# A change to a kernel

A Trainium2 kernel in raw Bass. Each change is traced through the code before it is run; then its result is given, and at the end why.

## The inputs

The reference program's inputs, by name, type and shape:

~~~text
x: float32 [8, 1024, 512]
ctx_1024: float32 [8, 1024, 512]
mask_Bx1x1xS2_bf1: bool [8, 1, 1, 1024]
L0_xattn_Wq: float32 [512, 512]
L0_xattn_Wk: float32 [512, 512]
L0_xattn_Wv: float32 [512, 512]
L0_xattn_Wo: float32 [512, 512]
L0_ffn_W_r: float32 [512, 512]
L0_ffn_W_k: float32 [512, 512]
L0_ffn_W_v: float32 [512, 512]
L0_ffn_mu_r: float32 [512]
L0_ffn_mu_k: float32 [512]
~~~

## The kernel

This version passes the check below. Parts that the changes do not touch are left out, as marked.

~~~python
from contextlib import ExitStack
import concourse.bass as bass
from concourse import mybir
from concourse.alu_op_type import AluOpType as ALU
F32 = mybir.dt.float32
F32R = mybir.dt.float32r
U8 = mybir.dt.uint8
ACT = mybir.ActivationFunctionType
B, L, D = 8, 1024, 512
H, DH = 16, 32
P = 128
C = D // P
BLK = 512
NB = L // BLK
TT = BLK // P
HG = P // DH
G = H // HG
QT = L // P
KC = L // P
NG = B * G
STACK = 3 * DH + 1
EPS = 1e-5
SCALE = float(1.0 / DH ** 0.5)
MASKED = float(2.0 ** 120)
# ... lines 25 to 36 left out
def prepare_weights(nc, tag, weights, halves, ident, identity_made, first, mask=None, mask_rows=None):
    with ExitStack() as ctx:
        nat = [ctx.enter_context(nc.sbuf_tensor(f"{tag}_nat{k}", [P, C, D], F32)) for k in range(len(weights))]
        banks = [ctx.enter_context(nc.psum_tensor(f"{tag}_bank{k}", [P, D], F32)) for k in range(4)]
        loaded = [ctx.enter_context(nc.semaphore(f"{tag}_loaded{k}")) for k in range(len(weights))]
        transposed = ctx.enter_context(nc.semaphore(f"{tag}_transposed"))
        high_made = ctx.enter_context(nc.semaphore(f"{tag}_high"))
        low_made = ctx.enter_context(nc.semaphore(f"{tag}_low"))
        if mask is not None:
            mask_in = ctx.enter_context(nc.sbuf_tensor("mask_in", [B, L], U8))
            mask_row = ctx.enter_context(nc.sbuf_tensor("mask_row", [B, L], F32R))
            mask_loaded = ctx.enter_context(nc.semaphore("mask_loaded"))
            mask_made = ctx.enter_context(nc.semaphore("mask_made"))
            mask_stored = ctx.enter_context(nc.semaphore("mask_stored"))
        block = ctx.enter_context(nc.Block())
        @block.sync
        def _(sp):
            for k, w in enumerate(weights):
                sp.dma_start(nat[k][:], w.rearrange("(o p) c -> p o c", p=P)).then_inc(loaded[k], 16)
            if mask is not None:
                sp.dma_start(mask_in[:], mask.rearrange("b x y k -> (b x y) k")).then_inc(mask_loaded, 16)
                sp.wait_ge(mask_made, 1)
                for g in range(G):
                    sp.dma_start(mask_rows.rearrange("(b g) k -> g b k", g=G)[g],
                                 mask_row[:].bitcast(F32)).then_inc(mask_stored, 16)
                sp.wait_ge(mask_stored, 16 * G)
        @block.gpsimd
        def _(pool):
            if first:
                make_identity(nc, ident, identity_made)
        @block.tensor
        def _(pe):
            pe.wait_ge(identity_made, 2)
            for k in range(len(weights)):
                pe.wait_ge(loaded[k], 16)
                for c in range(C):
                    n = k * C + c
                    if n >= 4:
                        pe.wait_ge(low_made, n - 3)
                    for o in range(C):
                        last = nc.tensor.transpose(banks[n % 4][:, o * P:(o + 1) * P],
                                                   nat[k][:, o, c * P:(c + 1) * P], ident[:])
                    last.then_inc(transposed, 1)
        @block.scalar
        def _(act):
            for k in range(len(weights)):
                for c in range(C):
                    n = k * C + c
                    act.wait_ge(transposed, n + 1)
                    nc.scalar.activation(halves[k][0][:, c, :], banks[n % 4][:], ACT.Copy).then_inc(high_made, 1)
        @block.vector
        def _(dve):
            for k in range(len(weights)):
                for c in range(C):
                    n = k * C + c
                    dve.wait_ge(high_made, n + 1)
                    nc.vector.tensor_tensor(halves[k][1][:, c, :], banks[n % 4][:],
                                            halves[k][0][:, c, :].bitcast(F32), ALU.subtract).then_inc(low_made, 1)
            if mask is not None:
                dve.wait_ge(mask_loaded, 16)
                nc.vector.tensor_scalar(mask_row[:], mask_in[:], MASKED, -MASKED, ALU.mult, ALU.add).then_inc(mask_made, 1)
def project(nc, x, ctx_in, wq, wk, wv, ident, q_half, k_half, v_rows, q_scale=SCALE):
    with ExitStack() as ctx:
        def sb(name, shape, dt=F32):
            return ctx.enter_context(nc.sbuf_tensor("a_" + name, shape, dt))
        def sem(name):
            return ctx.enter_context(nc.semaphore("a_" + name))
# ... lines 104 to 115 left out
        t_bank = [ctx.enter_context(nc.psum_tensor(f"a_t{k}", [P, BLK], F32)) for k in range(2)]
        p_bank = [ctx.enter_context(nc.psum_tensor(f"a_p{k}", [P, BLK], F32)) for k in range(6)]
        x_loaded = [sem(f"x_loaded{j}") for j in range(NB)]
        c_loaded = [sem(f"c_loaded{j}") for j in range(NB)]
        PB = 3 * C
# ... lines 121 to 139 left out
        def _(sp):
            def load_x(i, j):
                sp.dma_start(x_in[j][:], x[i, j * BLK:(j + 1) * BLK, :].rearrange("(t p) c -> p t c", p=P)
                             ).then_inc(x_loaded[j], 16)
            def load_c(i, j):
                sp.dma_start(c_in[j][:], ctx_in[i, j * BLK:(j + 1) * BLK, :].rearrange("(t p) c -> p t c", p=P)
                             ).then_inc(c_loaded[j], 16)
            def store(i, j):
                n = NB * i + j
                for first, out, half, stored in ((0, q_out, q_half, q_stored), (C, k_out, k_half, k_stored)):
                    sp.wait_ge(bank_free, n * PB + (6 + first + C))
                    for s in range(2):
                        sp.dma_start(half[s][i, :, :, j * BLK:(j + 1) * BLK], out[s][:].bitcast(F32)
                                     ).then_inc(stored, 16)
                sp.wait_ge(bank_free, n * PB + (6 + PB))
                for g in range(G):
                    sp.dma_start(v_rows[i, g, :, j * TT:(j + 1) * TT, :], v_out[:, :, g * P:(g + 1) * P]
                                 ).then_inc(v_stored, 16)
            for j in range(NB):
                load_x(0, j)
                load_c(0, j)
            with sp.Fori(0, B - 1) as i:
                for j in range(NB):
                    sp.wait_ge(c_turned, (NB * i + j) * C + C)
                    load_c(i + 1, j)
                    sp.wait_ge(x_turned, (NB * i + j) * C + C)
                    load_x(i + 1, j)
                    store(i, j)
            for j in range(NB):
                store(B - 1, j)
            sp.wait_ge(q_stored, 32 * (NB * B + 1))
            sp.wait_ge(k_stored, 32 * (NB * B + 1))
            sp.wait_ge(v_stored, 16 * G * (NB * B + 1))
        @block.tensor
        def _(pe):
            def turn(src, i, j, before, turned):
                for c in range(C):
                    pe.wait_ge(t_free, (NB * i + j) * 2 * C + (before + c + 1))
                    for tt in range(TT):
                        last = nc.tensor.transpose(t_bank[c % 2][:, tt * P:(tt + 1) * P],
                                                   src[:, tt, c * P:(c + 1) * P], ident[:])
                    last.then_inc(turned, 1)
            def turn_x(i, j):
                pe.wait_ge(normalised, (NB * i + j) + 1)
                turn(x_in[j], i, j, 0, x_turned)
            def turn_c(i, j):
                pe.wait_ge(c_loaded[j], i * 16 + 16)
                turn(c_in[j], i, j, C, c_turned)
            def stage(i, j, ahead):
                n = NB * i + j
                turn_c(i, j)
                for first, w, src in ((0, wq, xT), (C, wk, cT)):
                    pe.wait_ge(t_free, n * 2 * C + (2 + C + first))
                    for o in range(C):
                        pe.wait_ge(bank_free, n * PB + (first + o + 1))
                        products(nc, p_bank[(first + o) % 6][:], lambda s, c: w[s][:, c, o * P:(o + 1) * P],
                                 lambda s, c: src[s][:, c, :]).then_inc(projected, 1)
                if ahead:
                    turn_x(*ahead)
                for tt in range(TT):
                    pe.wait_ge(bank_free, n * PB + (2 * C + tt + 1))
                    products(nc, p_bank[(2 * C + tt) % 6][:], lambda s, c: cT[s][:, c, tt * P:(tt + 1) * P],
                             lambda s, c: wv[s][:, c, :]).then_inc(projected, 1)
            turn_x(0, 0)
            with pe.Fori(0, B - 1) as i:
                stage(i, 0, (i, 1))
                stage(i, 1, (i + 1, 0))
            stage(B - 1, 0, (B - 1, 1))
            stage(B - 1, 1, None)
        @block.gpsimd
        def _(pool):
            nc.gpsimd.memset(power[:], -0.5).then_inc(power_made, 1)
            pool.wait_ge(power_made, 1)
            with pool.Fori(0, NB * B) as n:
                pool.wait_ge(variance_made, n + 1)
                nc.gpsimd.tensor_tensor(rstd[:], variance[:], power[:], ALU.pow).then_inc(rstd_made, 1)
        @block.scalar
        def _(act):
            act.sem_inc(q_stored, 32)
            act.sem_inc(k_stored, 32)
            def split_high(i, j, dst, turned):
                for c in range(C):
                    act.wait_ge(turned, (NB * i + j) * C + (c + 1))
                    nc.scalar.activation(dst[:, c, :], t_bank[c % 2][:], ACT.Copy).then_inc(turned_high, 1)
            def stage(i, j, ahead):
                n = NB * i + j
                split_high(i, j, cT[0], c_turned)
                for out, stored, first, scale in ((q_out, q_stored, 0, SCALE), (k_out, k_stored, C, 1.0)):
                    act.wait_ge(stored, n * 32 + 32)
                    for o in range(C):
                        act.wait_ge(projected, n * PB + (first + o + 1))
                        nc.scalar.activation(out[0][:, o, :], p_bank[(first + o) % 6][:], ACT.Copy, scale=scale
                                             ).then_inc(out_high, 1)
                if ahead:
                    split_high(*ahead, xT[0], x_turned)
            split_high(0, 0, xT[0], x_turned)
            with act.Fori(0, B - 1) as i:
                stage(i, 0, (i, 1))
                stage(i, 1, (i + 1, 0))
            stage(B - 1, 0, (B - 1, 1))
            stage(B - 1, 1, None)
        @block.vector
        def _(dve):
# ... lines 243 to 245 left out
            def moments_of(i, j):
# ... lines 247 to 256 left out
                dve.wait_ge(moments_made, n + 1)
                nc.vector.tensor_scalar(variance[:], moments[:, :, 1], EPS, None, ALU.add).then_inc(variance_made, 1)
            def normalise(i, j):
                dve.wait_ge(rstd_made, (NB * i + j) + 1)
# ... lines 261 to 264 left out
            def split_low(i, j, before, dst):
                for c in range(C):
                    dve.wait_ge(turned_high, (NB * i + j) * 2 * C + (before + c + 1))
                    nc.vector.tensor_tensor(dst[1][:, c, :], t_bank[c % 2][:], dst[0][:, c, :].bitcast(F32),
                                            ALU.subtract).then_inc(t_free, 1)
            def stage(i, j, ahead):
                n = NB * i + j
# ... lines 272 to 296 left out
def attend(nc, q_half, k_half, v_rows, mask_rows, inverse_rows, ident, attended):
    with ExitStack() as ctx:
        def sb(name, shape, dt=F32):
            return ctx.enter_context(nc.sbuf_tensor("b_" + name, shape, dt))
        def sem(name):
            return ctx.enter_context(nc.semaphore("b_" + name))
        U = KC * HG
        HALVES = 2 * HG * QT
        M0, M1, TURN = 3, 28, 28
        SUMS, INVERT, DIVIDE = 4, 12, TURN
        RING = 4
        ADDED = 6
        A = HG * (ADDED - 1)
        W = HG * L // P
        q_stack = [sb(f"q_stack{p}", [STACK + 2, HG, L], F32R) for p in range(2)]
        k_stack = [sb(f"k_stack{p}", [STACK + 2, HG, L], F32R) for p in range(2)]
        v_in = [sb(f"v_in{p}", [P, KC, P]) for p in range(2)]
        prob = [sb(f"prob{k}", [P, HG, L]) for k in range(RING)]
        acc = [sb(f"acc{p}", [P, HG, L]) for p in range(2)]
        neg_max = sb("neg_max", [P, HG * QT, 2])
        neg_row_max = sb("neg_row_max", [P, HG * QT])
        max_half = [sb(f"max_half{s}", [HG * QT, P], F32R) for s in range(2)]
        ones_block = sb("ones_block", [P, DH])
        sums = sb("sums", [P, L])
        sums_in = sb("sums_in", [P, W])
        inverse = sb("inverse", [P, W])
        inverse_wide = sb("inverse_wide", [P, L])
        raw = sb("raw", [P, L])
        result = [sb(f"result{p}", [P, L]) for p in range(2)]
        m_bank = [ctx.enter_context(nc.psum_tensor(f"b_m{k}", [P, BLK], F32)) for k in range(2)]
        score = [ctx.enter_context(nc.psum_tensor(f"b_score{k}", [P, L], F32)) for k in range(2)]
        out_bank = ctx.enter_context(nc.psum_tensor("b_out", [P, L], F32))
        ones_made = sem("ones_made")
        ones_set = sem("ones_set")
        block_made = sem("block_made")
        head_loaded = [[sem(f"head_loaded{p}_{h}") for h in range(HG)] for p in range(2)]
        v_loaded = [sem(f"v_loaded{p}") for p in range(2)]
        m_filled = sem("m_filled")
        m_free = sem("m_free")
        row_max_made = sem("row_max_made")
        max_high = sem("max_high")
        max_set = sem("max_set")
        scored = sem("scored")
        exp_made = sem("exp_made")
        gathered = sem("gathered")
        pool_added = sem("pool_added")
        sums_moved = sem("sums_moved")
        inverse_made = sem("inverse_made")
        inverse_stored = sem("inverse_stored")
        inverse_loaded = sem("inverse_loaded")
# ... lines 347 to 350 left out
        def uses(first, last):
            found = []
            for u in range(U):
                if not last and M0 <= u < M1:
                    found += [(u, "half", n) for n in range(HALVES * (u - M0) // (M1 - M0), HALVES * (u - M0 + 1) // (M1 - M0))]
                if not first and u in (SUMS, SUMS + 1):
                    found.append((u, "sums", u - SUMS))
                if not last and u == TURN:
                    found.append((u, "turn", 0))
            return found
        START = [(0, "half", n) for n in range(HALVES)] + [(0, "turn", 0)]
        FIRST, MIDDLE, LAST, END = uses(True, False), uses(False, False), uses(False, True), [
            (0, "sums", 0), (0, "sums", 1)]
        def used(g, plan):
            if plan is START:
                return 0
            if plan is FIRST:
                return len(START)
            before = len(START) + len(FIRST) - len(MIDDLE)
            return g * len(MIDDLE) + (before + (len(LAST) - len(MIDDLE) if plan is END else 0))
        def slot(p, plan, n):
            g = 2 - p if plan is MIDDLE else NG - 1 if plan is LAST else NG if plan is END else 0
            return (used(g, plan) + n) % 2
        def read(g, plan, kind):
            return used(g, plan) + (2 + max(n for n, use in enumerate(plan) if use[1] == kind) + 1)
        def filled(g, plan, kind):
            return read(g, plan, kind) - 2
        def groups(eng, group):
            group(0, 0, FIRST)
            with eng.Fori(0, NG // 2 - 1) as i:
                group(i * 2 + 1, 1, MIDDLE)
                group(i * 2 + 2, 0, MIDDLE)
            group(NG - 1, 1, LAST)
        LOADS = 7
        @block.sync
        def _(sp):
            def load_head(g, p, h):
                done = head_loaded[p][h]
                for stack, half, order in ((q_stack, q_half, (0, 0, 1)), (k_stack, k_half, (0, 1, 0))):
                    for r, s in enumerate(order):
                        sp.dma_start(stack[p][r * DH:(r + 1) * DH, h, :].bitcast(F32), half[s][g, h * DH:(h + 1) * DH, :]
                                     ).then_inc(done, 16)
                sp.dma_start(k_stack[p][STACK - 1:STACK, h, :].bitcast(F32), mask_rows[g].rearrange("(a k) -> a k", a=1)
                             ).then_inc(done, 16)
            def load_v(g, p):
                sp.dma_start(v_in[p][:], v_rows[g]).then_inc(v_loaded[p], 16)
            def set_maxima(g, p, plan):
                sp.wait_ge(m_free, read(g if plan is START else g - 1, plan, "turn"))
                for s in range(2):
                    sp.dma_start(q_stack[p][STACK + s:STACK + s + 1, :, :].bitcast(F32), max_half[s][:].bitcast(F32)
                                 ).then_inc(max_set, 16)
            def spread_inverse(g, plan):
                sp.wait_ge(m_free, read(g + 1, plan, "sums"))
                for h in range(HG):
                    sp.dma_start(sums_in[h * DH:(h + 1) * DH, :], sums[h * DH:h * DH + 1, :]).then_inc(sums_moved, 16)
                sp.wait_ge(inverse_made, g + 1)
                sp.dma_start(inverse_rows[g].rearrange("h (a w) -> (h a) w", w=W), inverse[:]).then_inc(inverse_stored, 16)
                sp.wait_ge(inverse_stored, g * 16 + 16)
                sp.wait_ge(divided, g + 1)
                for h in range(HG):
                    sp.dma_start(inverse_wide[h * DH:(h + 1) * DH, :],
                                 inverse_rows[g, h:h + 1, :].broadcast_to([DH, L])).then_inc(inverse_loaded, 16)
            def store(g, p):
                sp.wait_ge(divided, g + 2)
                sp.dma_start(attended[g], result[p][:]).then_inc(stored[p], 16)
            def group(g, p, plan):
                if plan is not FIRST:
                    if plan is MIDDLE:
                        sp.wait_ge(scored, g * U)
                        for h in range(HG):
                            load_head(g + 1, 1 - p, h)
                        sp.wait_ge(gathered, g * (2 * KC) + 2 * RING)
                        load_v(g + 1, 1 - p)
                    spread_inverse(g - 1, plan)
                if plan is not LAST:
                    set_maxima(g + 1, 1 - p, plan)
                if plan is not FIRST:
                    store(g - 1, 1 - p)
            sp.wait_ge(ones_made, 1)
            for p in range(2):
                for stack, first, rows in ((q_stack, STACK - 1, 1), (k_stack, STACK, 2)):
                    sp.dma_start(stack[p][first:first + rows, :, :].bitcast(F32),
                                 prob[0][0:rows, :, :]).then_inc(ones_set, 16)
            for p in range(2):
                for h in range(HG):
                    load_head(p, p, h)
                load_v(p, p)
            set_maxima(0, 0, START)
            groups(sp, group)
            spread_inverse(NG - 1, END)
            store(NG - 1, 1)
            for p in range(2):
                sp.wait_ge(stored[p], 16 * (NG // 2 + 1))
        @block.tensor
        def _(pe):
            def unit(g, p, u):
                if u == 0:
                    pe.wait_ge(max_set, g * 32 + 32)
                h, kc = u % HG, u // HG
                for half in range(2):
                    last = nc.tensor.matmul(score[u % 2][:, half * BLK:(half + 1) * BLK], k_stack[p][:, h, kc * P:(kc + 1) * P],
                                            q_stack[p][:, h, half * BLK:(half + 1) * BLK], start=True, stop=True)
                last.then_inc(scored, 1)
            def gather(g, p, kc, half):
                if kc == 0 and half == 0:
                    pe.wait_ge(raw_made, g + 1)
                    pe.wait_ge(v_loaded[p], (g - p) * 8 + 16)
                pe.wait_ge(exp_made, g * U + (kc * HG + HG))
                for h in range(HG):
                    last = nc.tensor.matmul(out_bank[h * DH:(h + 1) * DH, half * BLK:(half + 1) * BLK],
                                            v_in[p][:, kc, h * DH:(h + 1) * DH], prob[kc % RING][:, h, half * BLK:(half + 1) * BLK],
                                            start=kc == 0, stop=kc == KC - 1, tile_position=(0, h * DH))
                last.then_inc(gathered, 1)
            def m_use(g, p, plan, n):
                _, kind, k = plan[n]
                bank = m_bank[slot(p, plan, n)]
                pe.wait_ge(m_free, used(g, plan) + (n + 1))
                if kind == "half":
                    after, q = (g, p) if plan is START else (g + 1, 1 - p), k // 2
                    h, qt = q // QT, q % QT
                    if k % (2 * QT) == 0:
                        pe.wait_ge(head_loaded[after[1]][h], (after[0] - after[1]) * (8 * LOADS) + 16 * LOADS)
                    last = nc.tensor.matmul(bank[:], q_stack[after[1]][0:STACK, h, qt * P:(qt + 1) * P],
                                            k_stack[after[1]][0:STACK, h, k % 2 * BLK:(k % 2 + 1) * BLK], start=True, stop=True)
                elif kind == "turn":
                    pe.wait_ge(row_max_made, g + (1 if plan is START else 2))
                    last = nc.tensor.transpose(bank[0:HG * QT, 0:P], neg_row_max[:], ident[:])
                else:
                    pe.wait_ge(pool_added, (g + 1) * A)
                    parts = [acc[1 - p]] + [prob[kc % RING] for kc in range(ADDED, KC)]
                    for r, part in enumerate(parts):
                        for h in range(HG):
                            last = nc.tensor.matmul(bank[h * DH:(h + 1) * DH, :], ones_block[:], part[:, h, k * BLK:(k + 1) * BLK],
                                                    start=r == 0, stop=r == len(parts) - 1, tile_position=(0, h * DH))
                last.then_inc(m_filled, 1)
            def group(g, p, plan):
                for u in range(U):
                    here = [n for n, use in enumerate(plan) if use[0] == u]
                    for n in here[:1]:
                        m_use(g, p, plan, n)
                    if u + 2 < U:
                        pe.wait_ge(exp_made, g * U + (u + 1))
                        unit(g, p, u + 2)
                    elif plan is not LAST:
                        pe.wait_ge(exp_made, g * U + (u + 1))
                        unit(g + 1, 1 - p, u + 2 - U)
                    for n in here[1:]:
                        m_use(g, p, plan, n)
                    if u % 4 in (1, 3):
                        if u > 4:
                            gather(g, p, u // 4 - 1, u % 4 // 2)
                        elif plan is not FIRST:
                            gather(g - 1, 1 - p, KC - 1, u % 4 // 2)
            pe.sem_inc(gathered, 2 * RING)
            pe.wait_ge(block_made, 1)
            pe.wait_ge(ones_set, 64)
            for n in range(len(START)):
                m_use(0, 0, START, n)
            unit(0, 0, 0)
            unit(0, 0, 1)
            groups(pe, group)
            gather(NG - 1, 1, KC - 1, 0)
            gather(NG - 1, 1, KC - 1, 1)
# ... lines 514 to 516 left out
        def _(pool):
            nc.gpsimd.memset(prob[0][0:2, :, :], 1.0).then_inc(ones_made, 1)
            nc.gpsimd.memset(ones_block[:], 1.0).then_inc(block_made, 1)
            pool.sem_inc(pool_added, A)
            def group(g, p, plan):
                if plan is not FIRST:
                    pool.wait_ge(m_filled, filled(g - 1, MIDDLE, "sums"))
                for kc in range(1, ADDED):
                    for h in range(HG):
                        pool.wait_ge(exp_made, g * U + (kc * HG + h + 1))
                        if kc > 1:
                            pool.wait_ge(pool_added, (g + 1) * A + (HG * (kc - 2) + h + 1))
                        nc.gpsimd.tensor_tensor(acc[p][:, h, :], prob[0][:, h, :] if kc == 1 else acc[p][:, h, :],
                                                prob[kc % RING][:, h, :], ALU.add).then_inc(pool_added, 1)
            groups(pool, group)
        @block.scalar
        def _(act):
            act.sem_inc(raw_made, 1)
            act.wait_ge(ones_set, 64)
            def maxima_high(g, p, plan):
                act.wait_ge(m_filled, read(g if plan is START else g - 1, plan, "turn") - 2)
                if plan is not START:
                    act.wait_ge(max_set, g * 32)
                nc.scalar.activation(max_half[0][:], m_bank[slot(p, plan, len(plan) - 1)][0:HG * QT, 0:P], ACT.Copy
                                     ).then_inc(max_high, 1)
            def group(g, p, plan):
                for u in range(U):
                    h, kc = u % HG, u // HG
                    act.wait_ge(scored, g * U + (u + 1))
                    if h == 0:
                        act.wait_ge(gathered, g * (2 * KC) + (2 * kc + 2))
                    if kc >= RING:
                        act.wait_ge(pool_added, (g + 1) * A + (HG * (max(kc - RING, 1) - 1) + h + 1))
                    elif kc + KC - RING < ADDED:
                        act.wait_ge(pool_added, g * A + (HG * (kc + KC - RING - 1) + h + 1))
                    elif plan is not FIRST and h == 0:
                        act.wait_ge(m_filled, filled(g, plan, "sums"))
                    nc.scalar.activation(prob[kc % RING][:, h, :], score[u % 2][:], ACT.Exp).then_inc(exp_made, 1)
                    if plan is not FIRST and u == 5:
                        act.wait_ge(divided, g)
                        act.wait_ge(gathered, g * (2 * KC) + 2 * RING)
                        nc.scalar.activation(raw[:], out_bank[:], ACT.Copy).then_inc(raw_made, 1)
                    if plan is not LAST and u == TURN + 1:
                        maxima_high(g + 1, p, plan)
            maxima_high(0, 0, START)
            groups(act, group)
            act.wait_ge(divided, NG)
            act.wait_ge(gathered, NG * (2 * KC) + 2 * RING)
            nc.scalar.activation(raw[:], out_bank[:], ACT.Copy).then_inc(raw_made, 1)
        @block.vector
        def _(dve):
            dve.sem_inc(m_free, 2)
            dve.sem_inc(divided, 1)
            dve.sem_inc(sums_moved, 16)
            for p in range(2):
                dve.sem_inc(stored[p], 16)
            def m_use(g, p, plan, n):
                _, kind, k = plan[n]
                bank = m_bank[slot(p, plan, n)]
                dve.wait_ge(m_filled, used(g, plan) + (n + 1))
                if kind == "half":
                    nc.vector.tensor_reduce(neg_max[:, k // 2, k % 2:k % 2 + 1], bank[:], mybir.AxisListType.X, ALU.max,
                                            negate=True).then_inc(m_free, 1)
                    if k == HALVES - 1:
                        dve.wait_ge(m_free, used(g, plan) + (2 + n + 1))
                        nc.vector.tensor_tensor(neg_row_max[:], neg_max[:, :, 0], neg_max[:, :, 1], ALU.min
                                                ).then_inc(row_max_made, 1)
                elif kind == "turn":
                    dve.wait_ge(max_high, g + (1 if plan is START else 2))
                    nc.vector.tensor_tensor(max_half[1][:], bank[0:HG * QT, 0:P], max_half[0][:].bitcast(F32), ALU.subtract
                                            ).then_inc(m_free, 1)
                else:
                    if k == 0:
                        dve.wait_ge(sums_moved, (g - 1) * 64 + 16)
                    nc.vector.tensor_copy(sums[:, k * BLK:(k + 1) * BLK], bank[:]).then_inc(m_free, 1)
            def invert(g):
                dve.wait_ge(sums_moved, g * 64 + 64 + 16)
                nc.vector.reciprocal(inverse[:], sums_in[:]).then_inc(inverse_made, 1)
            def divide(g, p):
                dve.wait_ge(stored[p], (g - p) * 8 + 16)
                dve.wait_ge(raw_made, g + 2)
                dve.wait_ge(inverse_loaded, g * 64 + 64)
                nc.vector.tensor_tensor(result[p][:], raw[:], inverse_wide[:], ALU.mult).then_inc(divided, 1)
            def group(g, p, plan):
                for u in range(U):
                    for n, use in enumerate(plan):
                        if use[0] == u:
                            m_use(g, p, plan, n)
                    if plan is not FIRST and u == INVERT:
                        invert(g - 1)
                    if plan is not FIRST and u == DIVIDE:
                        divide(g - 1, 1 - p)
            for n in range(len(START)):
                m_use(0, 0, START, n)
            groups(dve, group)
            for n in range(len(END)):
                m_use(NG, 0, END, n)
            invert(NG - 1)
            divide(NG - 1, 1)
def finish(nc, x, attended, mu, wo, wr, wk, wv, ident, out):
    with ExitStack() as ctx:
        def sb(name, shape, dt=F32):
            return ctx.enter_context(nc.sbuf_tensor("c_" + name, shape, dt))
        def sem(name):
            return ctx.enter_context(nc.semaphore("c_" + name))
# ... lines 622 to 626 left out
        part = [sb(f"part{c}", [P, BLK]) for c in range(3)]
# ... lines 628 to 641 left out
        t_bank = [ctx.enter_context(nc.psum_tensor(f"c_t{k}", [P, BLK], F32)) for k in range(2)]
        a_bank = [ctx.enter_context(nc.psum_tensor(f"c_a{k}", [P, BLK], F32)) for k in range(2)]
        v_bank = [ctx.enter_context(nc.psum_tensor(f"c_v{k}", [P, BLK], F32)) for k in range(4)]
# ... lines 645 to 681 left out
        def _(sp):
            def load_a(i, j):
                sp.dma_start(a_in[:], attended[i, :, :, j * BLK:(j + 1) * BLK].rearrange("g p t -> p g t")
                             ).then_inc(a_loaded, 16)
            def load_x(i, j):
                sp.dma_start(x1[j][:], x[i, j * BLK:(j + 1) * BLK, :].rearrange("(t p) c -> p t c", p=P)
                             ).then_inc(x_loaded[j], 16)
            def stage(i, j, after):
                n = NB * i + j
                if after:
                    sp.wait_ge(a_high, n + 2)
                    sp.wait_ge(a_low, n + 2)
                    load_a(*after)
                sp.wait_ge(final_made, n * TT + 2 * TT)
                sp.dma_start(out[i, j * BLK:(j + 1) * BLK, :].rearrange("(t p) c -> p t c", p=P), final[:]
                             ).then_inc(stored, 16)
                if after:
                    load_x(*after)
            for k in range(2):
                sp.dma_start(mus[k][:], mu[k].rearrange("(c p) -> p c", p=P), allow_slow_non_contiguous=True).then_inc(mu_loaded, 16)
            load_a(0, 0)
            load_x(0, 0)
            load_x(0, 1)
            sp.wait_ge(a_high, 1)
            sp.wait_ge(a_low, 1)
            load_a(0, 1)
            with sp.Fori(0, B - 1) as i:
                stage(i, 0, (i + 1, 0))
                stage(i, 1, (i + 1, 1))
            stage(B - 1, 0, None)
            stage(B - 1, 1, None)
            sp.wait_ge(stored, 16 * (NB * B + 1))
        @block.gpsimd
        def _(pool):
            nc.gpsimd.memset(power[:], -0.5).then_inc(power_made, 1)
            pool.wait_ge(power_made, 1)
            with pool.Fori(0, NB * B) as n:
                pool.wait_ge(a_high, n + 1)
                nc.gpsimd.tensor_tensor(a_half[1][:], a_in[:], a_half[0][:].bitcast(F32), ALU.subtract).then_inc(a_low, 1)
                pool.wait_ge(variance_made, n + 1)
                nc.gpsimd.tensor_tensor(rstd[:], variance[:], power[:], ALU.pow).then_inc(rstd_made, 1)
        @block.tensor
        def _(pe):
            def attention_out(n, before):
                pe.wait_ge(a_low, n + 1)
                for tt in range(TT):
                    pe.wait_ge(v_free, n * (2 * TT) + (before + tt + 1))
                    products(nc, v_bank[tt][:], lambda s, c: a_half[s][:, c, tt * P:(tt + 1) * P],
                             lambda s, c: wo[s][:, c, :]).then_inc(o_done, 1)
            def turn(n):
                pe.wait_ge(normalised, n + 1)
                for c in range(C):
                    pe.wait_ge(t_free, n * C + (c + 1))
                    for tt in range(TT):
                        last = nc.tensor.transpose(t_bank[c % 2][:, tt * P:(tt + 1) * P], xn[:, tt, c * P:(c + 1) * P], ident[:])
                    last.then_inc(turned, 1)
            def stage(n, ahead):
                pe.wait_ge(mix_low, n * (2 * C) + C)
                for o in range(C):
                    pe.wait_ge(a_free, n * (C + TT) + (o + 1))
                    products(nc, a_bank[o % 2][:], lambda s, c: wk[s][:, c, o * P:(o + 1) * P],
                             lambda s, c: xk[s][:, c, :]).then_inc(k_done, 1)
                if ahead:
                    attention_out(n + 1, -TT)
                pe.wait_ge(mix_low, n * (2 * C) + 2 * C)
                for tt in range(TT):
                    pe.wait_ge(a_free, n * (C + TT) + (C + tt + 1))
                    products(nc, a_bank[tt % 2][:], lambda s, c: xr[s][:, c, tt * P:(tt + 1) * P],
                             lambda s, c: wr[s][:, c, :]).then_inc(r_done, 1)
                if ahead:
                    turn(n + 1)
                pe.wait_ge(kact_low, n * C + 2 * C)
                for tt in range(TT):
                    pe.wait_ge(v_free, n * (2 * TT) + ((2 if ahead else 1) * TT + tt + 1))
                    products(nc, v_bank[tt][:], lambda s, c: kact[s][:, c, tt * P:(tt + 1) * P],
                             lambda s, c: wv[s][:, c, :]).then_inc(v_done, 1)
            attention_out(0, 0)
            turn(0)
            with pe.Fori(0, NB * B - 1) as n:
                stage(n, True)
            stage(NB * B - 1, False)
        @block.scalar
        def _(act):
            def a_split(n, first=False):
                act.wait_ge(a_loaded, n * 16 + 16)
                if not first:
                    act.wait_ge(o_done, n * TT)
                nc.scalar.activation(a_half[0][:], a_in[:], ACT.Copy).then_inc(a_high, 1)
            def turned_copy(n):
                act.wait_ge(carried, n + 1)
                for c in range(C):
                    act.wait_ge(turned, n * C + (c + 1))
                    nc.scalar.activation(xT[:, c, 1:1 + BLK], t_bank[c % 2][:], ACT.Copy).then_inc(t_free, 1)
            def mix_split(n, k):
                for c in range(C):
                    act.wait_ge(mix_made, n * (2 * C) + (k * C + c + 1))
                    nc.scalar.activation((xk, xr)[k][0][:, c, :], mixed[c][:], ACT.Copy).then_inc(mix_high, 1)
            def square_high(n, o):
                act.wait_ge(square_made, n * C + (o + 1))
                nc.scalar.activation(kact[0][:, o, :], act_sq[o][:], ACT.Copy).then_inc(kact_high, 1)
            def stage(n, ahead):
                if ahead:
                    a_split(n + 1)
                for o in range(C):
                    act.wait_ge(k_done, n * C + (o + 1))
                    act.wait_ge(kact_low, n * C + (o + 1))
                    nc.scalar.activation(act_sq[o][:], a_bank[o % 2][:], ACT.Relu).then_inc(a_free, 1)
                    if o:
                        square_high(n, o - 1)
                square_high(n, C - 1)
                act.wait_ge(final_made, n * TT + TT)
                for tt in range(TT):
                    act.wait_ge(r_done, n * TT + (tt + 1))
                    nc.scalar.activation(gate[:, tt, :], a_bank[tt % 2][:], ACT.Sigmoid).then_inc(a_free, 1)
                if ahead:
                    turned_copy(n + 1)
                    mix_split(n + 1, 0)
                    mix_split(n + 1, 1)
            a_split(0, first=True)
            turned_copy(0)
            mix_split(0, 0)
            mix_split(0, 1)
            with act.Fori(0, NB * B - 1) as n:
                stage(n, True)
            stage(NB * B - 1, False)
# ... lines 807 to 849 left out
                def whole(c):
                    dve.wait_ge(part_made, m + (c + 1))
                    nc.vector.scalar_tensor_tensor(mixed[c][:], xT[:, c, 1:1 + BLK], mus[1 - k][:, c:c + 1], part[c % 3][:],
                                                   ALU.mult, ALU.add).then_inc(mix_made, 1)
# ... lines 854 to 872 left out
                def square(o):
                    dve.wait_ge(a_free, n * (C + TT) + (2 + o + 1))
                    nc.vector.tensor_tensor(act_sq[o][:], act_sq[o][:], act_sq[o][:], ALU.mult).then_inc(square_made, 1)
# ... lines 876 to 907 left out
def block_program(nc, x, context, mask, wq, wk, wv, wo, wr, wkf, wvf, mu_r, mu_k, out):
    q_half = [nc.dram_tensor(f"q_half{s}", (B, G, P, L), F32) for s in range(2)]
    k_half = [nc.dram_tensor(f"k_half{s}", (B, G, P, L), F32) for s in range(2)]
    v_rows = nc.dram_tensor("v_rows", (B, G, P, KC, P), F32)
    mask_rows = nc.dram_tensor("mask_rows", (NG, L), F32)
    inverse_rows = nc.dram_tensor("inverse_rows", (NG, HG, L), F32)
    attended = nc.dram_tensor("attended", (NG, P, L), F32)
    with ExitStack() as ctx:
        ident = ctx.enter_context(nc.sbuf_tensor("ident", [P, P], F32))
        identity_made = ctx.enter_context(nc.semaphore("identity_made"))
        with ExitStack() as scope:
            w = [[scope.enter_context(nc.sbuf_tensor(f"qkv_w{k}_{s}", [P, C, D], F32R)) for s in range(2)] for k in range(3)]
# ... lines 920 to 927 left out
        with ExitStack() as scope:
            w = [[scope.enter_context(nc.sbuf_tensor(f"ork_w{k}_{s}", [P, C, D], F32R)) for s in range(2)] for k in range(4)]
# ... lines 930 to 932 left out
_INS = ['x', 'ctx_1024', 'mask_Bx1x1xS2_bf1', 'L0_xattn_Wq', 'L0_xattn_Wk', 'L0_xattn_Wv', 'L0_xattn_Wo',
        'L0_ffn_W_r', 'L0_ffn_W_k', 'L0_ffn_W_v', 'L0_ffn_mu_r', 'L0_ffn_mu_k']
def kernel(**inputs):
# ... lines 936 to 941 left out
    for name in _INS:
        a = _np.ascontiguousarray(inputs[name])
        arrays[f"in_{name}_dram"] = a
        args.append(nc.dram_tensor(f"in_{name}_dram", a.shape, _mybir.dt.from_np(a.dtype), kind="ExternalInput").ap())
    args.append(nc.dram_tensor("out_0_dram", (8, 1024, 512), _mybir.dt.float32, kind="ExternalOutput").ap())
# ... lines 947 to 950 left out
~~~

## The check

Each version is built for the chip and then run in the instruction-level simulator with its race detector on. The run must end, and the outputs must be finite and agree with the reference within bounds. A version can fail by a data race, a semaphore race, a deadlock, NaN or inf, wrong values, a read of memory that it has not written, or a refusal by the build. The simulator fills memory that was never written with NaN and refuses most reads of bytes that still belong to an earlier tile. The race detector takes semaphore waits and drains, with what follows from them, as order. Queue order serves between TensorE's matmuls and transposes, except in the row-tile case below; on another engine it does not order a compute instruction's write after an earlier compute instruction's read, whatever the distance. It also counts as data races, when nothing orders them, two engines on one PSUM bank and 32-partition quadrant, reads included; two matmuls from different row tiles of one tiling mode into one bank and quadrant; and two Pool instructions in which different Q7 cores both read or both write the same 16 partitions, the cores being counted from each operand's start partition. A wait on an engine's compute instruction covers its earlier compute instructions. Most reads of SBUF or PSUM bytes last written under another tensor's name are refused, padding included.

## Change 1, to the kernel above

~~~diff
--- before.py
+++ after.py
@@ -301,8 +301,8 @@
         def sem(name):
             return ctx.enter_context(nc.semaphore("b_" + name))
         U = KC * HG
-        HALVES = 2 * HG * QT
-        M0, M1, TURN = 3, 28, 28
+        TILES = HG * QT
+        M0, M1, TURN = 3, 27, 27
         SUMS, INVERT, DIVIDE = 4, 12, TURN
         RING = 4
         ADDED = 6
@@ -313,9 +313,8 @@
         v_in = [sb(f"v_in{p}", [P, KC, P]) for p in range(2)]
         prob = [sb(f"prob{k}", [P, HG, L]) for k in range(RING)]
         acc = [sb(f"acc{p}", [P, HG, L]) for p in range(2)]
-        neg_max = sb("neg_max", [P, HG * QT, 2])
-        neg_row_max = sb("neg_row_max", [P, HG * QT])
-        max_half = [sb(f"max_half{s}", [HG * QT, P], F32R) for s in range(2)]
+        neg_max = sb("neg_max", [P, TILES])
+        max_half = [sb(f"max_half{s}", [TILES, P], F32R) for s in range(2)]
         ones_block = sb("ones_block", [P, DH])
         sums = sb("sums", [P, L])
         sums_in = sb("sums_in", [P, W])
@@ -323,8 +322,8 @@
         inverse_wide = sb("inverse_wide", [P, L])
         raw = sb("raw", [P, L])
         result = [sb(f"result{p}", [P, L]) for p in range(2)]
-        m_bank = [ctx.enter_context(nc.psum_tensor(f"b_m{k}", [P, BLK], F32)) for k in range(2)]
-        score = [ctx.enter_context(nc.psum_tensor(f"b_score{k}", [P, L], F32)) for k in range(2)]
+        m_bank = [ctx.enter_context(nc.psum_tensor(f"b_m{k}", [P, L], F32)) for k in range(2)]
+        score = [ctx.enter_context(nc.psum_tensor(f"b_score{k}", [P, BLK], F32)) for k in range(2)]
         out_bank = ctx.enter_context(nc.psum_tensor("b_out", [P, L], F32))
         ones_made = sem("ones_made")
         ones_set = sem("ones_set")
@@ -333,13 +332,13 @@
         v_loaded = [sem(f"v_loaded{p}") for p in range(2)]
         m_filled = sem("m_filled")
         m_free = sem("m_free")
-        row_max_made = sem("row_max_made")
         max_high = sem("max_high")
         max_set = sem("max_set")
         scored = sem("scored")
         exp_made = sem("exp_made")
         gathered = sem("gathered")
         pool_added = sem("pool_added")
+        last_added = sem("last_added")
         sums_moved = sem("sums_moved")
         inverse_made = sem("inverse_made")
         inverse_stored = sem("inverse_stored")
@@ -352,13 +351,13 @@
             found = []
             for u in range(U):
                 if not last and M0 <= u < M1:
-                    found += [(u, "half", n) for n in range(HALVES * (u - M0) // (M1 - M0), HALVES * (u - M0 + 1) // (M1 - M0))]
+                    found += [(u, "tile", n) for n in range(TILES * (u - M0) // (M1 - M0), TILES * (u - M0 + 1) // (M1 - M0))]
                 if not first and u in (SUMS, SUMS + 1):
                     found.append((u, "sums", u - SUMS))
                 if not last and u == TURN:
                     found.append((u, "turn", 0))
             return found
-        START = [(0, "half", n) for n in range(HALVES)] + [(0, "turn", 0)]
+        START = [(0, "tile", n) for n in range(TILES)] + [(0, "turn", 0)]
         FIRST, MIDDLE, LAST, END = uses(True, False), uses(False, False), uses(False, True), [
             (0, "sums", 0), (0, "sums", 1)]
         def used(g, plan):
@@ -416,7 +415,7 @@
             def group(g, p, plan):
                 if plan is not FIRST:
                     if plan is MIDDLE:
-                        sp.wait_ge(scored, g * U)
+                        sp.wait_ge(scored, g * (2 * U))
                         for h in range(HG):
                             load_head(g + 1, 1 - p, h)
                         sp.wait_ge(gathered, g * (2 * KC) + 2 * RING)
@@ -443,19 +442,17 @@
                 sp.wait_ge(stored[p], 16 * (NG // 2 + 1))
         @block.tensor
         def _(pe):
-            def unit(g, p, u):
-                if u == 0:
+            def unit(g, p, u, half):
+                if u == 0 and half == 0:
                     pe.wait_ge(max_set, g * 32 + 32)
                 h, kc = u % HG, u // HG
-                for half in range(2):
-                    last = nc.tensor.matmul(score[u % 2][:, half * BLK:(half + 1) * BLK], k_stack[p][:, h, kc * P:(kc + 1) * P],
-                                            q_stack[p][:, h, half * BLK:(half + 1) * BLK], start=True, stop=True)
-                last.then_inc(scored, 1)
+                nc.tensor.matmul(score[half][:], k_stack[p][:, h, kc * P:(kc + 1) * P],
+                                 q_stack[p][:, h, half * BLK:(half + 1) * BLK], start=True, stop=True).then_inc(scored, 1)
             def gather(g, p, kc, half):
                 if kc == 0 and half == 0:
                     pe.wait_ge(raw_made, g + 1)
                     pe.wait_ge(v_loaded[p], (g - p) * 8 + 16)
-                pe.wait_ge(exp_made, g * U + (kc * HG + HG))
+                pe.wait_ge(exp_made, g * (2 * U) + (2 * (kc * HG + HG) + half - 1))
                 for h in range(HG):
                     last = nc.tensor.matmul(out_bank[h * DH:(h + 1) * DH, half * BLK:(half + 1) * BLK],
                                             v_in[p][:, kc, h * DH:(h + 1) * DH], prob[kc % RING][:, h, half * BLK:(half + 1) * BLK],
@@ -465,37 +462,37 @@
                 _, kind, k = plan[n]
                 bank = m_bank[slot(p, plan, n)]
                 pe.wait_ge(m_free, used(g, plan) + (n + 1))
-                if kind == "half":
-                    after, q = (g, p) if plan is START else (g + 1, 1 - p), k // 2
-                    h, qt = q // QT, q % QT
-                    if k % (2 * QT) == 0:
+                if kind == "tile":
+                    after = (g, p) if plan is START else (g + 1, 1 - p)
+                    h, qt = k // QT, k % QT
+                    if qt == 0:
                         pe.wait_ge(head_loaded[after[1]][h], (after[0] - after[1]) * (8 * LOADS) + 16 * LOADS)
-                    last = nc.tensor.matmul(bank[:], q_stack[after[1]][0:STACK, h, qt * P:(qt + 1) * P],
-                                            k_stack[after[1]][0:STACK, h, k % 2 * BLK:(k % 2 + 1) * BLK], start=True, stop=True)
+                    for half in range(2):
+                        last = nc.tensor.matmul(bank[:, half * BLK:(half + 1) * BLK],
+                                                q_stack[after[1]][0:STACK, h, qt * P:(qt + 1) * P],
+                                                k_stack[after[1]][0:STACK, h, half * BLK:(half + 1) * BLK], start=True, stop=True)
                 elif kind == "turn":
-                    pe.wait_ge(row_max_made, g + (1 if plan is START else 2))
-                    last = nc.tensor.transpose(bank[0:HG * QT, 0:P], neg_row_max[:], ident[:])
+                    pe.wait_ge(m_free, used(g, plan) + (n + 2))
+                    last = nc.tensor.transpose(bank[0:TILES, 0:P], neg_max[:], ident[:])
                 else:
+                    pe.wait_ge(last_added, g * HG)
                     pe.wait_ge(pool_added, (g + 1) * A)
-                    parts = [acc[1 - p]] + [prob[kc % RING] for kc in range(ADDED, KC)]
-                    for r, part in enumerate(parts):
+                    for r, part in enumerate((prob[ADDED % RING], acc[1 - p])):
                         for h in range(HG):
-                            last = nc.tensor.matmul(bank[h * DH:(h + 1) * DH, :], ones_block[:], part[:, h, k * BLK:(k + 1) * BLK],
-                                                    start=r == 0, stop=r == len(parts) - 1, tile_position=(0, h * DH))
+                            last = nc.tensor.matmul(bank[h * DH:(h + 1) * DH, 0:BLK], ones_block[:], part[:, h, k * BLK:(k + 1) * BLK],
+                                                    start=r == 0, stop=r == 1, tile_position=(0, h * DH))
                 last.then_inc(m_filled, 1)
             def group(g, p, plan):
                 for u in range(U):
                     here = [n for n, use in enumerate(plan) if use[0] == u]
-                    for n in here[:1]:
-                        m_use(g, p, plan, n)
-                    if u + 2 < U:
-                        pe.wait_ge(exp_made, g * U + (u + 1))
-                        unit(g, p, u + 2)
-                    elif plan is not LAST:
-                        pe.wait_ge(exp_made, g * U + (u + 1))
-                        unit(g + 1, 1 - p, u + 2 - U)
-                    for n in here[1:]:
-                        m_use(g, p, plan, n)
+                    for half in range(2):
+                        pe.wait_ge(exp_made, g * (2 * U) + (2 * u + half + 1))
+                        if u + 1 < U:
+                            unit(g, p, u + 1, half)
+                        elif plan is not LAST:
+                            unit(g + 1, 1 - p, 0, half)
+                        for n in here[half:half + 1]:
+                            m_use(g, p, plan, n)
                     if u % 4 in (1, 3):
                         if u > 4:
                             gather(g, p, u // 4 - 1, u % 4 // 2)
@@ -506,8 +503,8 @@
             pe.wait_ge(ones_set, 64)
             for n in range(len(START)):
                 m_use(0, 0, START, n)
-            unit(0, 0, 0)
-            unit(0, 0, 1)
+            unit(0, 0, 0, 0)
+            unit(0, 0, 0, 1)
             groups(pe, group)
             gather(NG - 1, 1, KC - 1, 0)
             gather(NG - 1, 1, KC - 1, 1)
@@ -523,7 +520,7 @@
                     pool.wait_ge(m_filled, filled(g - 1, MIDDLE, "sums"))
                 for kc in range(1, ADDED):
                     for h in range(HG):
-                        pool.wait_ge(exp_made, g * U + (kc * HG + h + 1))
+                        pool.wait_ge(exp_made, g * (2 * U) + 2 * (kc * HG + h + 1))
                         if kc > 1:
                             pool.wait_ge(pool_added, (g + 1) * A + (HG * (kc - 2) + h + 1))
                         nc.gpsimd.tensor_tensor(acc[p][:, h, :], prob[0][:, h, :] if kc == 1 else acc[p][:, h, :],
@@ -537,12 +534,11 @@
                 act.wait_ge(m_filled, read(g if plan is START else g - 1, plan, "turn") - 2)
                 if plan is not START:
                     act.wait_ge(max_set, g * 32)
-                nc.scalar.activation(max_half[0][:], m_bank[slot(p, plan, len(plan) - 1)][0:HG * QT, 0:P], ACT.Copy
+                nc.scalar.activation(max_half[0][:], m_bank[slot(p, plan, len(plan) - 1)][0:TILES, 0:P], ACT.Copy
                                      ).then_inc(max_high, 1)
             def group(g, p, plan):
                 for u in range(U):
                     h, kc = u % HG, u // HG
-                    act.wait_ge(scored, g * U + (u + 1))
                     if h == 0:
                         act.wait_ge(gathered, g * (2 * KC) + (2 * kc + 2))
                     if kc >= RING:
@@ -551,7 +547,10 @@
                         act.wait_ge(pool_added, g * A + (HG * (kc + KC - RING - 1) + h + 1))
                     elif plan is not FIRST and h == 0:
                         act.wait_ge(m_filled, filled(g, plan, "sums"))
-                    nc.scalar.activation(prob[kc % RING][:, h, :], score[u % 2][:], ACT.Exp).then_inc(exp_made, 1)
+                    for half in range(2):
+                        act.wait_ge(scored, g * (2 * U) + (2 * u + half + 1))
+                        nc.scalar.activation(prob[kc % RING][:, h, half * BLK:(half + 1) * BLK], score[half][:], ACT.Exp
+                                             ).then_inc(exp_made, 1)
                     if plan is not FIRST and u == 5:
                         act.wait_ge(divided, g)
                         act.wait_ge(gathered, g * (2 * KC) + 2 * RING)
@@ -574,21 +573,23 @@
                 _, kind, k = plan[n]
                 bank = m_bank[slot(p, plan, n)]
                 dve.wait_ge(m_filled, used(g, plan) + (n + 1))
-                if kind == "half":
-                    nc.vector.tensor_reduce(neg_max[:, k // 2, k % 2:k % 2 + 1], bank[:], mybir.AxisListType.X, ALU.max,
-                                            negate=True).then_inc(m_free, 1)
-                    if k == HALVES - 1:
-                        dve.wait_ge(m_free, used(g, plan) + (2 + n + 1))
-                        nc.vector.tensor_tensor(neg_row_max[:], neg_max[:, :, 0], neg_max[:, :, 1], ALU.min
-                                                ).then_inc(row_max_made, 1)
+                if kind == "tile":
+                    nc.vector.tensor_reduce(neg_max[:, k:k + 1], bank[:], mybir.AxisListType.X, ALU.max, negate=True
+                                            ).then_inc(m_free, 1)
                 elif kind == "turn":
                     dve.wait_ge(max_high, g + (1 if plan is START else 2))
-                    nc.vector.tensor_tensor(max_half[1][:], bank[0:HG * QT, 0:P], max_half[0][:].bitcast(F32), ALU.subtract
+                    nc.vector.tensor_tensor(max_half[1][:], bank[0:TILES, 0:P], max_half[0][:].bitcast(F32), ALU.subtract
                                             ).then_inc(m_free, 1)
                 else:
                     if k == 0:
                         dve.wait_ge(sums_moved, (g - 1) * 64 + 16)
-                    nc.vector.tensor_copy(sums[:, k * BLK:(k + 1) * BLK], bank[:]).then_inc(m_free, 1)
+                    nc.vector.tensor_copy(sums[:, k * BLK:(k + 1) * BLK], bank[:, 0:BLK]).then_inc(m_free, 1)
+            def add_last(g):
+                dve.wait_ge(gathered, g * (2 * KC) + (2 * RING + 2 * (ADDED + 1)))
+                for h in range(HG):
+                    dve.wait_ge(exp_made, g * (2 * U) + 2 * ((KC - 1) * HG + h + 1))
+                    nc.vector.tensor_tensor(prob[ADDED % RING][:, h, :], prob[ADDED % RING][:, h, :], prob[(KC - 1) % RING][:, h, :],
+                                            ALU.add).then_inc(last_added, 1)
             def invert(g):
                 dve.wait_ge(sums_moved, g * 64 + 64 + 16)
                 nc.vector.reciprocal(inverse[:], sums_in[:]).then_inc(inverse_made, 1)
@@ -598,6 +599,8 @@
                 dve.wait_ge(inverse_loaded, g * 64 + 64)
                 nc.vector.tensor_tensor(result[p][:], raw[:], inverse_wide[:], ALU.mult).then_inc(divided, 1)
             def group(g, p, plan):
+                if plan is not FIRST:
+                    add_last(g - 1)
                 for u in range(U):
                     for n, use in enumerate(plan):
                         if use[0] == u:
@@ -609,6 +612,7 @@
             for n in range(len(START)):
                 m_use(0, 0, START, n)
             groups(dve, group)
+            add_last(NG - 1)
             for n in range(len(END)):
                 m_use(NG, 0, END, n)
             invert(NG - 1)
~~~

### Trace

1. Hunks in order.
 - Constants: `HALVES` (64) becomes `TILES = HG * QT` = 32; M0, M1, TURN become 3, 27, 27. U = 32, RING = 4, ADDED = 6, A = 20.
 - SBUF: `neg_max` is [P, 32]; `neg_row_max` is removed; `max_half` keeps its shape.
 - PSUM: `m_bank` is 2 × [P, 1024], `score` is 2 × [P, 512].
 - Semaphores: `row_max_made` removed, `last_added` added.
 - Plans: kind "half" becomes "tile", TILES spread over u = 3..26; START has 32 tiles and a turn.
 - SP: `scored` counts 2U per group.
 - PE: `unit` takes a half; `gather`, `m_use` and the placement of uses in `group` are rewritten.
 - Pool and ACT: `exp_made` and `scored` counted by halves; ACT writes half rows of `prob`.
 - DVE: one reduce per tile over 1024 columns; `add_last` writes `prob[2]` and increments `last_added`, once per later group and once at the end.

2. PSUM space. `m_bank` 2 × 4 KiB, `score` 2 × 2 KiB, `out_bank` 4 KiB: 16 KiB per partition, exactly eight banks, as before (4 + 8 + 4). Each matmul still writes at most 512 columns, one bank. SBUF shrinks slightly.

3. Does the score ping-pong hold? PE waits `exp_made >= g * (2 * U) + (2 * u + half + 1)` and then writes `score[half]` for unit u+1. For g = 0, u = 0, half = 0 that is 1, the Exp that read `score[0]` for u = 0. For u = 31, half = 1 it is 64, then `unit(g + 1, 1 - p, 0, half)`. ACT waits `scored` at 2u + half + 1, and PE preloads two halves, so both advance. Every score half is read before it is overwritten.

4. Gather wait: `2 * (kc * HG + HG) + half - 1`. For kc = 0, half = 0: 7, which covers Exp of h = 3, half 0. For half = 1: 8, the last half. Both cover the columns read.

5. START. Tile n waits m_free >= n + 1; m_free starts at 2. The turn, n = 32, waits `used + (n + 2)` = 34, that is 32 reduces done, so `neg_max` is whole. DVE waits m_filled 1..32 for the tiles and 33 for the turn after `max_high`. All 33 uses are issued by `for n in range(len(START))`. This part advances and is ordered.

6. `add_last(0)`, at DVE's start of group 1, waits gathered >= 0 + 8 + 14 = 22. PE begins `gathered` at 8, so this is gather kc = 6, half 1, issued at u = 31 of group 0. `prob[2]` has then been read by the gather; `prob[3]` is read per head after exp_made 2 * (28 + h + 1). Pool adds only kc 1..5, so it does not touch kc 6 or 7 data. `acc` holds 0..5, `prob[2]` holds 6 + 7: the sum is complete. Both inputs start at partition 0. ACT overwrites `prob[2]` at kc = 2 and `prob[3]` at kc = 3 only after `m_filled` reaches filled(g, plan, "sums"), whose fills come after PE's `last_added` wait.

7. Which uses fall in each u? The tile range is 32*(u-3)//24 up to 32*(u-2)//24.
 - u = 3: 0..1, tile 0.
 - u = 4: 1..2, tile 1.
 - u = 5: 2..4, tiles 2 and 3.
 - u = 6: 4..5, tile 4.
 - u = 7: tile 5; u = 26: 30..32, tiles 30 and 31.
 In FIRST there are no sums, so u = 5 has two uses. In MIDDLE, u = 4 has tile 1 and sums 0, and u = 5 has tile 2, tile 3 and sums 1: three uses.

8. Does PE issue all three? The old code had `here[:1]` and then `here[1:]`, which covers any length. The new code is `for half in range(2): ... for n in here[half:half + 1]`. That takes here[0] and here[1] only. In MIDDLE at u = 5, here = [3, 4, 5]; index 5, `(5, "sums", 1)`, is never issued. No other PE code calls `m_use` for it. In LAST only sums exist, one at u = 4 and one at u = 5, so nothing is dropped there.

9. DVE's `group` still walks `for n, use in enumerate(plan)` and performs all 35 uses of MIDDLE. Follow g = 1. used(1, MIDDLE) = 35 + 31 = 66, equal to START's 33 plus FIRST's 33.
 - n = 0..4: PE fills to 71, DVE frees to 66 + 2 + 5 = 73.
 - PE n = 6 (tile 4) waits m_free >= 73: met. Its increment takes m_filled to 72.
 - DVE n = 5 waits m_filled >= 72: met by the fill of n = 6. It copies bank (66 + 5) % 2 = 1, where tile 2 of n = 3 still stands, into `sums`. The value is wrong but written.
 - PE n = 7 writes bank 1 and waits m_free >= 74, which needs that copy done. DVE n = 6 waits 73, met by the fill of n = 7, and reads bank 0; PE n = 8 waits 75, after that read. The banks stay ordered, with PE one use ahead.

10. Is a race met before the shift bites? Other readers of the count: ACT at u = 8 waits m_filled >= filled(1, MIDDLE, "sums") = 72; PE has issued sums 0 (n = 2) before that fill, and sums 1 reads nothing. Pool in group 2 would wait for the same value. SP's `spread_inverse(0, MIDDLE)` waits m_free 74, after DVE's copy at n = 5; its DMAs then read written `sums`. `invert(0)` gives reciprocals of stale scores in the second half; whether one is exactly zero depends on data, and exact zero is improbable. `divide(0, 0)` comes only at DVE u = 27.

11. End of group 1. PE has issued n = 0..33 without 5, so 33 fills: m_filled = 99. DVE has freed n = 0..32, so m_free = 66 + 2 + 33 = 101. DVE n = 33 (tile 31, u = 26) waits m_filled >= 66 + 34 = 100. PE at u = 27 reaches the turn, n = 34, and waits m_free >= 66 + 34 + 2 = 102; the earlier form `used + (n + 1)` = 101 is met. The fill to 100 can only come from that turn, and the free to 102 only from DVE's n = 33. Each waits for the other.

12. Can another engine break the pair? Only PE increments `m_filled`. `m_free` is incremented only by DVE after its initial 2. ACT goes on to `maxima_high` at u = 28 and waits for the turn's fill, 101. SP waits in `set_maxima` for m_free 103. All of them stop inside the first MIDDLE group.

13. Remaining places, briefly. The reduce reads a two-bank PSUM tile, one PSUM input, fp32. The sums matmuls use `bank[..., 0:BLK]`, one bank, with column tiles at h * 32, hence different quadrants. The Trainium skill's PSUM page says two matmuls from different row tiles collide on a bank; here the row position is 0 for all four.

14. Weighing. The certain fault is the third use of u = 5 in MIDDLE, cut off by `here[half:half + 1]`. Before it stops anything it leaves stale data in `sums`, but those values do not reach a finished output ahead of the stall. Bank access remains ordered by the shifted counts. The forecast is a hang in group 1, PE in the turn's `m_free` wait and DVE in the `m_filled` wait of tile 31.

Verdict before the run: it deadlocks (chance of passing: 2 in 100).

### Result

The version deadlocked.

~~~text
DeadlockException: Deadlock detected!
simulate(): machine quiescent with 10 timeline(s) still parked — deadlock:
  Core 0: PE waits for DVE, DVE waits for PE.
  The program has branches, so an instruction said to be still to come may never run.
  Core 0: PE is stuck at I-3118 (Matmult, kernel.py:476): b_m_free (Sem145) is 101 and must be >= 102. DVE I-5651 (TensorReduce, kernel.py:577) adds 1 on each pass of its loop, and DVE is stuck in that loop at I-5790; 73 more instructions would add to it.
  Core 0: DVE is stuck at I-5790 (TensorReduce, kernel.py:577): b_m_filled (Sem144) is 99 and must be >= 100. PE I-2676 (Matmult, kernel.py:471) adds 1 on each pass of its loop, and PE is stuck in that loop at I-3118; 71 more instructions would add to it.
  Core 0: SP is stuck at I-2053 (DMACopy, kernel.py:399): b_m_free (Sem145) is 101 and must be >= 103. DVE I-5651 (TensorReduce, kernel.py:577) adds 1 on each pass of its loop, and DVE is stuck in that loop at I-5790; 73 more instructions would add to it.
  Core 0: PL is stuck at I-4199 (TensorTensor, kernel.py:526): b_exp_made (Sem149) is 121 and must be >= 138. ACT I-458
~~~

## Trying a fix

Step 8 found it: `here[half:half + 1]` drops `(5, "sums", 1)`. Step 11 gives PE's m_free 101 against 102 and DVE's m_filled 99 against 100; step 12 gives SP's 103. The message is cut in ACT's line. Half 1 must issue every remaining use.

~~~diff
--- before.py
+++ after.py
@@ -492,5 +492,5 @@
                         elif plan is not LAST:
                             unit(g + 1, 1 - p, 0, half)
-                        for n in here[half:half + 1]:
+                        for n in here[1:] if half else here[:1]:
                             m_use(g, p, plan, n)
                     if u % 4 in (1, 3):
~~~

PE now issues all 35 uses of MIDDLE in plan order, so the turn's wait for 102 follows 33 tile and sums fills plus one more, and DVE frees tile 31. The second sums matmul at u = 5 needs `last_added` 4 and `pool_added` 40, both from group 0, and comes before ACT's wait at u = 8. The risk is a race or value fault in later groups, hidden by the stall; recounting END and the `prob` overwrites shows none. Chance of passing: 90 in 100.

The patched version passed the check.

The run confirms that issuing the third use ends the stall with no second fault that the check reports; on a chip the patched version was not run. It cures the fault and gives up no part of the change. "The message is cut in ACT's line" is false: it is cut in Pool's line, where that line begins to name an ACT instruction, and no line for ACT itself is shown. "both from group 0" is wrong for `pool_added`: 20 of the 40 is Pool's `sem_inc`. The 4 of `last_added` are for group 0's data, though `add_last(0)` runs at DVE's start of group 1. Setting `SUMS` to 6 would likewise leave at most two uses per u (not run).

## Why change 1 failed

The deciding rule is in the code: PE and DVE count the same plan positions, so a use that one of them skips shifts every later wait of the other on that one's count. Before the change, `here[:1]` and `here[1:]` covered lists of any length. Waits that can never be met are a cause of kernel hangs by the Trainium skill's page on debugging hangs, so a chip would hang too (not run).

The trace in hindsight. The forecast was right, by the real cause; steps 8 and 11 decided it.

Step 12 is false twice. "ACT goes on to `maxima_high`": PE stops in u = 27 after half 0 of unit 28, so ACT's `exp_made` stays at 121 and its next wait is `scored` at 64 + 58 = 122, before `maxima_high`. "All of them stop inside the first MIDDLE group": Pool is in group 2, waiting for 128 + 10 = 138.

Step 5's "33 for the turn after `max_high`" reverses the code: `m_filled` is waited first.

The result settles that the shifted counts of step 9 reach the stall without an earlier report. The stale half of `sums` in step 10 is gone in the patched version, which issues `sums` 1.

To carry over. When a loop over a list of scheduled uses is split into slices, take the longest list any plan yields and check that the slices cover all of it, since another engine counts every entry.
